# A change to a kernel

A Trainium2 kernel in raw Bass. Each change is traced through the code before it is run; then its result is given, and at the end why.

## The inputs

From the reference program:

~~~python
kernel_name = 'mk_gnn_resnorm_d4_gnn_r64_2d95d7'
~~~

The reference program's inputs, by name, type and shape:

~~~text
x: float32 [100000, 128]
src: int32 [50000]
dst: int32 [50000]
edge_attr_18: float32 [50000, 18]
edge_attr_54: float32 [50000, 54]
edge_weight: float32 [50000]
L0_gnn_W: float32 [256, 128]
L0_gnn_b: float32 [128]
L1_gnn_lin_W: float32 [128, 128]
L1_gnn_lin_b: float32 [128]
L1_gnn_f1_W1: float32 [64, 54]
L1_gnn_f1_W2: float32 [128, 64]
L1_gnn_f2_W1: float32 [64, 18]
L1_gnn_f2_W2: float32 [128, 64]
L1_gnn_conv1_rel_W: float32 [128, 128]
L1_gnn_conv1_rel_b: float32 [128]
L1_gnn_conv1_root_W: float32 [128, 128]
L1_gnn_conv2_rel_W: float32 [128, 128]
L1_gnn_conv2_rel_b: float32 [128]
L1_gnn_conv2_root_W: float32 [128, 128]
L1_gnn_lin1_W: float32 [128, 128]
L1_gnn_lin1_b: float32 [128]
L1_gnn_lin2_W: float32 [128, 128]
L1_gnn_lin2_b: float32 [128]
L1_gnn_cat_W: float32 [128, 256]
L1_gnn_cat_b: float32 [128]
L1_gnn_norm_w: float32 [128]
L1_gnn_norm_b: float32 [128]
L1_gnn_norm_ms: float32 [128]
L1_gnn_lins_W: float32 [3, 128, 128]
L1_gnn_lins_b: float32 [3, 128]
L1_gnn_final_W: float32 [128, 128]
L1_gnn_final_b: float32 [128]
L2_gnn_W: float32 [128, 128]
L2_gnn_b: float32 [128]
L3_gnn_W: float32 [128, 128]
L3_gnn_b: float32 [128]
L3_gnn_gamma: float32 [128]
L3_gnn_beta: float32 [128]
~~~

## The kernel

This version passes the check below. Parts that the changes do not touch are left out, as marked.

~~~python
import concourse.bass as bass
from concourse import mybir
from contextlib import ExitStack
F32 = mybir.dt.float32
BF16 = mybir.dt.bfloat16
I32 = mybir.dt.int32
ALU = mybir.AluOpType
ACT = mybir.ActivationFunctionType
P = 128
H = 128
G = 4
BLK = G * P
# ... lines 13 to 21 left out
DMA = 16
# ... lines 23 to 28 left out
    def sem(name):
        held.append(nc.alloc_semaphore(name=f"{phase}_{name}"))
        return held[-1]
    ctx.callback(clear)
    return sem
class Turn:
    def __init__(self, q, slot, unroll):
        self.q, self.slot, self.unroll = q, slot, unroll
    @property
    def b(self):
        return self.q * self.unroll + self.slot
    @property
    def fixed(self):
        return isinstance(self.q, int)
    def of(self, ring):
        return self.slot % ring
    def round(self, ring):
        return self.q * (self.unroll // ring) + self.slot // ring
    def back(self, lag):
        k = self.slot - lag
        return Turn(self.q + k // self.unroll, k % self.unroll, self.unroll)
    def pair(self):
        return Turn(self.q, self.slot // 2, self.unroll // 2)
    def twice(self, i):
        return Turn(self.q, 2 * self.slot + i, 2 * self.unroll)
    def live(self, n):
        return not self.fixed or 0 <= self.b < n
    def past(self, n):
        return not self.fixed or self.b >= n
# ... lines 58 to 65 left out
def after(eng, sem, count, most=None):
    if isinstance(count, int):
        count = count if most is None else min(count, most)
        if count <= 0:
            return
    eng.wait_ge(sem, count)
def landed(ring, i, parts=1):
    turns = i // ring if isinstance(i, int) else i.round(ring)
    return (turns + 1) * (DMA * parts)
def live(i, n):
    return 0 <= i < n
# ... lines 77 to 82 left out
def load_row_pair(sp, rows, table, m, sem):
    sp.dma_start(rows.rearrange("p h c -> p (h c)"),
                 table[:, 2 * m * BLK:2 * (m + 1) * BLK].broadcast_to([P, 2 * BLK])).then_inc(sem, DMA)
def turn_squares(nc, out, rows):
    return nc.vector.transpose(out, rows.rearrange("p j (c k) -> p c j k", c=4))
def store_squares(sp, table, turned, sem):
    sp.dma_start(table, turned).then_inc(sem, DMA)
def load_squares(sp, turned, table, sem):
# ... lines 91 to 96 stand in the diff
    return bank[:, :, :].rearrange("p j f -> p (j f)")
def to4(row):
    return row[:, :].unsqueeze(1).broadcast_to([P, G, H])
def per_row(v):
    return v.unsqueeze(2).broadcast_to([P, G, H])
def gather(nc, rows, table, idx, sem):
    for j in range(G):
        nc.gpsimd.indirect_dma_start(out=rows[:, j, :], out_offset=None, in_=table,
                                     in_offset=bass.IndirectOffsetOnAxis(ap=idx[:, j:j + 1], axis=0)).then_inc(sem, DMA)
def scatter(nc, table, idx, rows, sem):
    for j in range(G):
        nc.gpsimd.indirect_dma_start(out=table, out_offset=bass.IndirectOffsetOnAxis(ap=idx[:, j:j + 1], axis=0),
                                     in_=rows[:, j, :], in_offset=None, bounds_check=table.shape[0] - 1,
                                     oob_is_err=False).then_inc(sem, DMA)
COUNT, MEAN_OF, SQUARES = range(3)
PARTS = 7
# ... lines 113 to 131 left out
def transpose4(nc, bank, rows, ident):
    for j in range(G):
        i = nc.tensor.transpose(bank[:, j, :], rows[:, j, :], ident[:, :])
    return i
def split_row(nc, s, row3, part, rest, then):
    then(nc.vector.tensor_copy(part[:, :], rest[:, 0, :]))
    then(nc.vector.tensor_tensor(rest[:, 1, :], rest[:, 0, :], part[:, :], ALU.subtract))
    then(nc.vector.tensor_scalar(row3, part[:, :], s["ident"][0:3, 0:1], None, ALU.mult))
    then(nc.vector.tensor_copy(part[:, :], rest[:, 1, :]))
    then(nc.vector.tensor_tensor(rest[:, 0, :], rest[:, 1, :], part[:, :], ALU.subtract))
    then(nc.vector.scalar_tensor_tensor(row3, part[:, :], s["ident"][0:3, 1:2], row3, ALU.mult, ALU.add))
    then(nc.vector.scalar_tensor_tensor(row3, rest[:, 0, :], s["ident"][0:3, 2:3], row3, ALU.mult, ALU.add))
def build(nc, a, out, n_nodes):
    NB = a["x"].shape[0] // BLK
    EB = a["dst_rows"].shape[0] // BLK
# ... lines 147 to 150 left out
    NROWS, EROWS = NB * BLK, EB * BLK
    def dram(name, shape, dt=F32):
        return nc.dram_tensor(name, shape, dt, kind="Internal").ap()
    tab = dict(
# ... lines 155 to 157 left out
        home=dram("home", (NROWS, 1), I32), home_mask=dram("home_mask", (1, NROWS), BF16),
        cont=dram("cont_row", (1, EROWS), BF16), pen=dram("pen_row", (1, EROWS), BF16),
        ends=dram("ends_row", (1, EROWS), BF16), cnt=dram("cnt_row", (1, EROWS)), sdeg=dram("sdeg_rows9", (9, EROWS), BF16))
    with ExitStack() as top:
        def sb(name, shape, dt=F32):
            return top.enter_context(nc.sbuf_tensor(name, shape, dt))
        s = dict(
            src=sb("src_cols", [P, EB * G], I32), dst=sb("dst_cols", [P, EB * G], I32),
            scat=sb("scatter_cols", [P, EB * G], I32), at=sb("edge_row_cols", [P, EB * G], I32),
            home=sb("home_cols", [P, EB * G], I32), node=sb("node_cols", [P, NB, G], I32),
            ew=sb("edge_weight_cols", [P, EB * G]),
            ident=sb("ident", [P, P]), eps=sb("eps", [P, 2]), ones=sb("ones", [1, P]), half=sb("minus_half", [P, 32]),
            w0=sb("w0", [P, 2, H]), wsum=sb("w0_sum", [P, H]), wneg=sb("w0_neg", [P, H]), b0=sb("b0_row", [P, H]),
            lin=sb("lin", [P, H]), A1=sb("A1", [P, H]), R1=sb("R1", [P, H]), A2=sb("A2", [P, H]), R2=sb("R2", [P, H]),
# ... lines 172 to 181 left out
        ring = dict(rows=sb("ring_rows", [P, 8, G, H]), own=sb("ring_own", [P, 8, G, H]), cont=sb("ring_cont", [P, 8, BLK], BF16),
                    home=sb("ring_home", [P, 2, NB // 2, G], I32))
        def arriving(phase, **rings):
            return {m: [nc.alloc_semaphore(name=f"{phase}_{m}{i}") for i in range(n)] for m, n in rings.items()}
        to_edges1 = arriving("edges1", homes_in=4, rows_in=4, own_in=4, cont_in=2, ea_in=4, home_in=2, hT_saved=2)
        h_saved = arriving("edges1", h_saved=4)["h_saved"]
        to_edges2 = arriving("edges2", rows_in=8, own_in=8, cont_in=8)
        with ExitStack() as early:
            def eb(name, shape, dt=F32):
                return early.enter_context(nc.sbuf_tensor(name, shape, dt))
            first = dict(
                x=eb("p_x", [P, 4, G, H]), xs=eb("p_xs", [P, 2, G, H]), xd=eb("p_xd", [P, 2, G, H]),
# ... lines 194 to 207 left out
def setup(nc, a, tab, s, first, arrivals, ring, EB, NB):
    with ExitStack() as ctx:
        def sb(name, shape, dt=F32):
            return ctx.enter_context(nc.sbuf_tensor(name, shape, dt))
        sem = phase_semaphores(nc, ctx, "setup")
        W = EB * G
        NROWS, EROWS = NB * BLK, EB * BLK
# ... lines 215 to 255 left out
        loads = [(s["w0"][:, :, :], a["L0_gnn_W"].rearrange("(s k) o -> k s o", s=2)),
                 (s["lin"][:, :], a["lin_T"]), (s["cat"][:, :, :], a["cat_T"].rearrange("(s k) o -> k s o", s=2)),
# ... lines 258 to 274 left out
        def _(sp):
# ... lines 276 to 291 left out
            sp.dma_start(tab["home"].rearrange("(p r) o -> p (r o)", p=P), rownum[:, :]).then_inc(home_stored, DMA)
# ... lines 293 to 323 left out
        def _(pool):
            nc.gpsimd.memset(f2w1[:, :], 0.0).then_inc(pads_cleared, 1)
            nc.gpsimd.memset(s["ident"][:, :], 0.0).then_inc(consts, 1)
# ... lines 327 to 331 left out
            nc.gpsimd.affine_select(out=s["ident"][:, :], in_=s["ident"][:, :], compare_op=ALU.not_equal, fill=1.0,
# ... lines 333 to 335 left out
            nc.gpsimd.iota(s["node"][:, :, :].rearrange("p (b h) j -> p b (h j)", h=2), pattern=[[2 * BLK, NB // 2], [1, 2 * G]], base=0, channel_multiplier=2 * G)
            nc.gpsimd.memset(s["half"][:, :], -0.5)
# ... lines 338 to 340 left out
            gather(nc, first["xs"][:, 0], a["x"], s["src"][:, 0:G], arrivals["xs_in"][0])
            gather(nc, first["xd"][:, 0], a["x"], s["dst"][:, 0:G], arrivals["xd_in"][0])
        @block.tensor
        def _(pe):
            pe.wait_ge(masks, 5)
            pe.wait_ge(consts, 6)
            nc.tensor.matmul(ps_k[:, 0, :], pre[:, W - 1:W], s["ident"][:, :], start=True, stop=True)
            nc.tensor.matmul(ps_k[:, 1, :], cntA[:, W - 1:W], s["ident"][:, :], start=True, stop=True).then_inc(linked, 1)
# ... lines 349 to 362 left out
            for c in range(4):
                i = nc.tensor.transpose(ps_d[:, c, :], cnt_t[:, c, :], s["ident"][0:KC, 0:KC])
            i.then_inc(cnt_turned, 1)
        @block.vector
        def _(dve):
# ... lines 368 to 371 left out
            nc.vector.tensor_tensor(cont[:, :], dst_r[:, :], prv_r[:, :], ALU.is_equal).then_inc(masks, 1)
# ... lines 373 to 392 left out
            nc.vector.tensor_tensor(same[:, :], s["dst"][:, :], nxt[:, :], ALU.is_equal).then_inc(masks, 1)
# ... lines 394 to 420 left out
def nodes01(nc, a, tab, s, first, arrivals, ring, to_edges1, NB, EB):
    with ExitStack() as ctx:
        def sb(name, shape, dt=F32):
            return ctx.enter_context(nc.sbuf_tensor(name, shape, dt))
        def ps(name):
            return ctx.enter_context(nc.psum_tensor(name, [P, G, P], F32))
        sem = phase_semaphores(nc, ctx, "nodes01", sum(arrivals.values(), []))
        def col(c):
            return s["cols"][:, c:c + 1]
        x, xs, xd, pen = first["x"], first["xs"], first["xd"], first["pen"]
        v, o = sb("p_v", [P, 4, G, H]), sb("p_o", [P, 4, G, H])
        xT, x1T, xx = sb("p_xT", [P, 2, BLK]), sb("p_x1T", [P, 2, BLK]), sb("p_xx", [P, 4, BLK])
# ... lines 433 to 441 left out
        bank_t, bank_o, bank_l, bank_u, bank_h, bank_r, bank_s, bank_e = (ps(f"p_ps{i}") for i in range(8))
# ... lines 443 to 526 left out
        def _(pool):
# ... lines 528 to 539 left out
            def rows_spaced(rows, idx, sem):
# ... lines 541 to 571 left out
                    nc.gpsimd.tensor_tensor(rs[:, q.of(2), lo:hi], guard[:, q.of(2), lo:hi], s["half"][:, lo:hi],
                                            ALU.pow).then_inc(rooted, 1)
# ... lines 574 to 585 left out
        def _(pe):
# ... lines 587 to 594 left out
            def step(t):
                e = t.pair().back(1)
                even = t.slot % 2 == 0
                if t.live(NB):
                    pe.wait_ge(x_in[t.pair().of(2)], landed(2, t.pair()))
                    bank_t_left(t)
                    transpose4(nc, bank_t, x[:, t.of(4)], s["ident"]).then_inc(x_turned, 1)
# ... lines 602 to 615 left out
                if t.live(NB):
                    pe.wait_ge(x_copied, t.b + 1)
                    after(pe, biased, t.b)
                    for j in range(G):
                        i = nc.tensor.matmul(bank_o[:, j, :], xT[:, t.of(2), tile(j)], s["w0"][:, 0, :],
# ... lines 621 to 628 left out
                if n.live(NB):
# ... lines 630 to 634 left out
                    transpose4(nc, bank_t, o[:, n.of(4)], s["ident"]).then_inc(x1_turned, 1)
                if even and e.live(EB):
                    pe.wait_ge(xs_in[e.of(2)], landed(2, e, G))
                    after(pe, scanned, e.b)
                    transpose4(nc, bank_s, xs[:, e.of(2)], s["ident"]).then_inc(s_turned, 1)
# ... lines 640 to 656 left out
                if even and e.live(EB):
                    pe.wait_ge(xd_in[e.of(2)], landed(2, e, G))
# ... lines 659 to 664 left out
                    transpose4(nc, bank_t, xd[:, e.of(2)], s["ident"]).then_inc(xd_turned, 1)
# ... lines 666 to 671 left out
                if n.live(NB):
                    pe.wait_ge(x1_copied, n.b + 1)
                    after(pe, h1_ready, n.b)
                    nc.tensor.matmul(flat(bank_l), s["lin"][:, :], x1T[:, n.of(2), :],
# ... lines 676 to 678 left out
        def _(act):
# ... lines 680 to 683 left out
            def step(t):
                even = t.slot % 2 == 0
                if t.live(NB):
                    act.wait_ge(x_turned, t.b + 1)
                    after(act, product, t.b - 1)
                    nc.scalar.activation(xT[:, t.of(2), :], flat(bank_t), ACT.Copy).then_inc(x_copied, 1)
# ... lines 690 to 693 left out
                if n.live(NB):
                    act.wait_ge(u_done1, n.b + 1)
                    after(act, cat_done, n.b - 1)
                    nc.scalar.activation(h1[:, n.of(2), :], flat(bank_l), ACT.Silu, bias=col(B1)).then_inc(h1_ready, 1)
# ... lines 698 to 703 left out
                if n.live(NB):
                    act.wait_ge(x1_turned, n.b + 1)
                    after(act, lined, n.b - 1)
                    nc.scalar.activation(x1T[:, n.of(2), :], flat(bank_t), ACT.Copy).then_inc(x1_copied, 1)
                n = t.back(2)
                if n.live(NB):
                    q, c = n.pair(), n.slot % 2 * G
                    act.wait_ge(scaled, q.b + 1)
                    if n.past(4):
                        act.wait_ge(saved[q.of(2)], landed(2, q.back(2)))
# ... lines 714 to 716 left out
                e = t.pair().back(1)
                if even and e.live(EB):
                    act.wait_ge(xd_turned, e.b + 1)
                    after(act, e_product, e.b - 1)
                    nc.scalar.activation(xdT[:, e.of(2), :], flat(bank_t), ACT.Copy).then_inc(xd_copied, 1)
                q = t.pair().back(1)
                e = q.back(1)
                if even == (t.fixed and t.b >= NB) and e.live(EB):
                    act.wait_ge(scaled, q.b + 1)
                    if e.past(2):
                        act.wait_ge(e_saved[e.of(2)], landed(2, e.back(2)))
# ... lines 728 to 734 left out
                if n.live(NB):
                    act.wait_ge(lined, n.b + 1)
                    after(act, r0_ready, n.b - 3)
                    nc.scalar.activation(xx[:, n.of(4), :], flat(bank_l), ACT.Silu, bias=col(LIN_B)).then_inc(active, 1)
            staggered(act, FIRST, NB, STEPS, UNROLL, step)
        @block.vector
        def _(dve):
            def residual(i, n):
# ... lines 743 to 746 left out
                elif n.past(4):
                    dve.wait_ge(h_saved[n.pair().of(2)], landed(2, n.pair().back(2)))
                nc.vector.tensor_tensor(hs[i + 1][:, n.of(4 if i == 2 else 2), :], act_out[i][:, :], hs[i][:, n.of(2), :],
                                        ALU.add).then_inc(r_added[i], 1)
            def step(t):
                even = t.slot % 2 == 0
                e = t.pair().back(1)
# ... lines 754 to 759 left out
                n, q = t, t.pair()
                if n.live(NB):
                    c = n.slot % 2 * G
# ... lines 763 to 766 left out
                    dve.wait_ge(x_in[q.of(2)], landed(2, q))
                    nc.vector.scalar_tensor_tensor(v[:, n.of(4)], v[:, n.of(4)], 0.0, x[:, n.of(4)],
                                                   ALU.max, ALU.add).then_inc(summed, 1)
                q = t.pair().back(1)
# ... lines 771 to 777 left out
                n, q = t, t.pair()
                if n.live(NB):
                    c = n.slot % 2 * G
# ... lines 781 to 786 left out
                n = t.pair().back(3)
                if even and n.live(EB):
                    dve.wait_ge(e_applied, n.b + 1)
                    if n.past(2):
                        dve.wait_ge(squares_saved[n.of(2)], landed(2, n.back(2)))
                    turn_squares(nc, oeT[:, n.of(2), :], oe[:, n.of(2)]).then_inc(e_squared, 1)
                if even and e.live(EB):
                    dve.wait_ge(s_turned, e.b + 1)
                    dve.wait_ge(pen_in[e.of(2)], landed(2, e))
                    after(dve, scanned, e.b)
                    after(dve, e_product, e.b - 1)
                    nc.vector.tensor_tensor_scan(run[:, e.of(2), :], pen[:, e.of(2), :], flat(bank_s),
                                                 initial=run[:, 1 - e.of(2), BLK - 1:BLK] if e.past(1) else 0.0,
# ... lines 800 to 805 left out
                if n.live(NB):
# ... lines 807 to 809 left out
                    nc.vector.scalar_tensor_tensor(hs[0][:, n.of(2), :], flat(bank_h), col(CAT_B), xx[:, n.of(4), :],
                                                   ALU.add, ALU.add).then_inc(r0_ready, 1)
                q = t.pair()
                if not even and e.live(EB):
                    dve.wait_ge(e_biased, e.b + 1)
                    dve.wait_ge(xd_in[e.of(2)], landed(2, e, G))
# ... lines 816 to 859 left out
            def step_and_more(t):
                step(t)
                if t.fixed and t.b == LATE:
                    bias_rows(s["b2x3"], s["b2"]).then_inc(b2_split, 1)
                if t.fixed and t.b == LATE + 2:
                    bias_rows(s["b3x3"], s["b3"])
                if t.fixed and t.b == LATE + 4:
                    default_row()
                if t.fixed and t.b == LATE + 6:
                    degrees()
                if t.fixed and t.b == LATE + 8:
# ... lines 871 to 874 left out
def edges1(nc, a, tab, s, ring, to_edges1, h_saved, NB, EB, LAST):
    with ExitStack() as ctx:
        def sb(name, shape, dt=F32):
            return ctx.enter_context(nc.sbuf_tensor(name, shape, dt))
        def ps(name):
            return ctx.enter_context(nc.psum_tensor(name, [P, G, P], F32))
        sem = phase_semaphores(nc, ctx, "edges1", sum(to_edges1.values(), []))
        def col(c):
            return s["cols"][:, c:c + 1]
# ... lines 884 to 890 stand in the diff
        hs = [sb(f"q_r{i}", [P, 2, BLK]) for i in range(3)] + [ring["own"][:, 4:8].rearrange("p r j f -> p r (j f)")]
        act_out = [sb(f"q_s{i}", [P, BLK]) for i in range(3)]
        last = sb("q_last", [P, BLK])
        hn, hm = sb("q_hn", [P, 4, BLK]), sb("q_hm", [P, 2, BLK])
        nmask = sb("q_nmask", [P, 4, BLK], BF16)
        NC = 2
        CB = NB // NC
        home, at_home = ring["home"], sb("q_at_home", [P, NB, G])
# ... lines 899 to 901 left out
        bank_t, bank_l, bank_f1, bank_f2, bank_u1, bank_u2, bank_h, bank_r = (ps(f"q_ps{i}") for i in range(8))
        homes_in, rows_in, own_in, cont_in, ea_in, home_in, hT_saved = (
# ... lines 904 to 909 stand in the diff
             "scanned2", "u_done1", "u_done2", "h1_ready", "h2_ready", "cat_done", "r0_ready", "masked", "e_counted",
             "n_masked", "n_counted"))
        compared, bounded, mask_stored = sem("compared"), sem("bounded"), sem("mask_stored")
        shared, gathered, added = sem("shared"), sem("gathered"), sem("added")
        r_done, r_act, r_added = ([sem(f"{m}{i}") for i in range(3)] for m in ("r_done", "r_act", "r_added"))
        MASK_AT, DENSE_AT, DENSE_LAG = 5, 8, 1
        STEPS = EB + 3
        UNROLL, FIRST, LOOP_TO = 4, 16, EB // 4 * 4
        def dense(t):
            behind = DENSE_AT - DENSE_LAG
# ... lines 920 to 928 stand in the diff
        def _(sp):
            home_v = tab["home"].rearrange("(b p h) o -> p b (h o)", p=P, h=2 * G)
            for c in range(NC):
                sp.dma_start(home[:, c].rearrange("p (b h) j -> p b (h j)", h=2),
                             home_v[:, c * NB // 4:(c + 1) * NB // 4, :]).then_inc(home_in[c], DMA)
            for t in range(EB + 10):
                if t == DENSE_AT:
# ... lines 936 to 942 stand in the diff
                for m in (m.b for m in dense(Turn(t // UNROLL, t % UNROLL, UNROLL))):
                    after(sp, n_masked, 2 * m - 2)
# ... lines 945 to 962 left out
                    load_row_pair(sp, ends[:, e % 4:e % 4 + 2, :], tab["ends"], e // 2, ends_in[e // 2 % 2])
                e = t - 6
# ... lines 965 to 970 stand in the diff
            def pause(j):
                if j == G - 1:
# ... lines 973 to 975 left out
            for t in range(EB + 2):
                if t == MASK_AT + 1:
                    pool.wait_ge(compared, NC)
                    nc.gpsimd.affine_select(out=spare[:, :], in_=at_home[:, NB - 2:NB, :].rearrange("p h j -> p (h j)"), compare_op=ALU.is_ge, fill=0.0,
                                            base=LAST - 1, pattern=[[-1, 2 * G]], channel_multiplier=-2 * G).then_inc(bounded, 1)
                e = t - 2
# ... lines 982 to 988 stand in the diff
                            in_offset=bass.IndirectOffsetOnAxis(ap=s["home"][:, e * G + j:e * G + j + 1], axis=0)).then_inc(
                                rows_in[e % 4], DMA)
                        pause(j)
                if 4 <= t < EB:
                    after(pool, r_act[1], t - 8)
                    for j in range(G):
                        k = t * G + j
                        nc.gpsimd.indirect_dma_start(
                            out=s["home"][:, k:k + 1], out_offset=None, in_=tab["home"],
                            in_offset=bass.IndirectOffsetOnAxis(ap=s["src"][:, k:k + 1], axis=0)).then_inc(
                                homes_in[t % 4], DMA)
                        pause(j)
# ... lines 1001 to 1011 stand in the diff
                    after(pe, r_act[2], n.b)
                    nc.tensor.matmul(flat(bank_r), s["lins"][:, 0, :], hs[0][:, n.of(2), :],
                                     start=True, stop=True).then_inc(r_done[0], 1)
                n = t.back(1)
                if n.live(EB):
                    pe.wait_ge(active_o, n.b + 1)
                    after(pe, h1_ready, n.b)
                    nc.tensor.matmul(flat(bank_u1), s["R1"][:, :], xx[:, n.of(2), :], start=True, stop=False)
                    pe.wait_ge(scanned1, n.b + 1)
# ... lines 1021 to 1029 stand in the diff
                    pe.wait_ge(r_added[0], n.b + 1)
                    nc.tensor.matmul(flat(bank_r), s["lins"][:, 1, :], hs[1][:, n.of(2), :],
                                     start=True, stop=True).then_inc(r_done[1], 1)
                n = t.back(1)
                if n.live(EB):
                    after(pe, h2_ready, n.b)
                    nc.tensor.matmul(flat(bank_u2), s["R2"][:, :], xx[:, n.of(2), :], start=True, stop=False)
# ... lines 1037 to 1039 left out
                if t.live(EB):
                    pe.wait_ge(ea_in[t.of(4)], landed(4, t, 2))
# ... lines 1042 to 1060 left out
                if t.live(EB):
                    pe.wait_ge(own_in[t.of(4)], landed(4, t, 4))
                    pe.wait_ge(active_g, t.b + 1)
                    nc.tensor.matmul(flat(bank_l), s["lin"][:, :], by_row(flat(own[:, t.of(4)])),
                                     start=True, stop=True).then_inc(lined_o, 1)
# ... lines 1066 to 1072 stand in the diff
                                                    s["ident"][:, :])
                        i.then_inc(turned, 1)
            staggered(pe, FIRST, LOOP_TO, STEPS, UNROLL, step)
        @block.scalar
        def _(act):
            def residual(i, n):
                act.wait_ge(r_done[i], n.b + 1)
# ... lines 1080 to 1090 stand in the diff
                n = t.back(1)
                if n.live(EB):
                    act.wait_ge(u_done1, n.b + 1)
                    after(act, cat_done, n.b - 1)
                    nc.scalar.activation(h1[:, n.of(2), :], flat(bank_u1), ACT.Silu, bias=col(B1)).then_inc(h1_ready, 1)
                if t.live(EB):
                    act.wait_ge(lined_g, t.b + 1)
                    after(act, mul2, t.b - 1)
                    nc.scalar.activation(xs[:, t.of(2), :], flat(bank_l), ACT.Silu, bias=col(LIN_B)).then_inc(active_g, 1)
# ... lines 1100 to 1108 left out
                    residual(2, n)
                if t.live(EB):
                    act.wait_ge(lined_o, t.b + 1)
# ... lines 1112 to 1120 stand in the diff
        def _(dve):
            def residual(i, n):
                dve.wait_ge(r_act[i], n.b + 1)
# ... lines 1124 to 1126 left out
                elif n.fixed and n.b == 0:
                    for q in range(2):
                        dve.wait_ge(hT_saved[q], DMA * (NB // 4))
                elif n.past(4):
                    dve.wait_ge(h_saved[n.of(4)], landed(4, n.back(4)))
# ... lines 1132 to 1134 left out
            def mask_pair(m):
                for n in (m.twice(0), m.twice(1)):
                    dve.wait_ge(hn_in[m.of(2)], landed(2, m))
                    dve.wait_ge(nmask_in[m.of(2)], landed(2, m))
# ... lines 1139 to 1154 left out
            def add_parts():
                dve.wait_ge(gathered, PARTS - 1)
                means, squares = s["parts"][:, 0:PARTS - 1, 0], s["parts"][:, 0:PARTS - 1, 1]
                nc.vector.scalar_tensor_tensor(s["spare7"][:, :], means, 1.0, means, ALU.mult, ALU.mult).then_inc(added, 1)
                dve.wait_ge(added, 1)
                nc.vector.tensor_tensor(squares, s["spare7"][:, :], squares, ALU.add).then_inc(added, 1)
# ... lines 1161 to 1170 stand in the diff
                n = t.back(3)
                if n.live(EB):
                    dve.wait_ge(r_added[2], n.b + 1)
                    dve.wait_ge(ends_in[n.pair().of(2)], landed(2, n.pair()))
# ... lines 1175 to 1179 left out
                if t.fixed and t.b in PART_AT:
# ... lines 1181 to 1188 left out
                if t.fixed and t.b == EB + 1:
# ... lines 1190 to 1195 left out
                if t.live(EB):
# ... lines 1197 to 1199 left out
                    nc.vector.tensor_tensor(m1[:, :], flat(bank_f1), xs[:, t.of(2), :], ALU.mult).then_inc(mul1, 1)
                    after(dve, scanned2, t.b)
                    nc.vector.tensor_tensor(m2[:, :], flat(bank_f2), xs[:, t.of(2), :], ALU.mult).then_inc(mul2, 1)
                n = t.back(1)
                if n.live(EB):
                    dve.wait_ge(cat_done, n.b + 1)
                    after(dve, r_done[0], n.b - 1)
# ... lines 1207 to 1212 stand in the diff
                    dve.wait_ge(mul1, t.b + 1)
                    after(dve, u_done1, t.b - 1)
                    nc.vector.tensor_tensor_scan(run1[:, k, :], cont[:, t.of(4), :], m1[:, :],
                                                 initial=run1[:, prev, BLK - 1:BLK] if t.past(1) else 0.0,
                                                 op0=ALU.mult, op1=ALU.add).then_inc(scanned1, 1)
                    dve.wait_ge(mul2, t.b + 1)
                    after(dve, u_done2, t.b - 1)
# ... lines 1220 to 1230 stand in the diff
                    dve.wait_ge(shared, 1)
                    nc.vector.scalar_tensor_tensor(s["shares"][:, 1:2], s["shares"][:, 0:1], -2.0 * share, s["shares"][:, 0:1],
                                                   ALU.add, ALU.mult).then_inc(shared, 1)
                if t.fixed and t.b == MASK_AT - 1:
                    dve.wait_ge(bounded, 1)
                    nc.vector.tensor_copy(at_home[:, NB - 2:NB, :].rearrange("p h j -> p (h j)"), spare[:, :]).then_inc(compared, 1)
            staggered(dve, FIRST, SUM_FROM, STEPS, UNROLL, step)
def nodes23(nc, tab, s, ring, to_edges2, h_saved, NB, EB, LAST):
    with ExitStack() as ctx:
        def sb(name, shape, dt=F32):
            return ctx.enter_context(nc.sbuf_tensor(name, shape, dt))
        def ps(name):
            return [ctx.enter_context(nc.psum_tensor(f"{name}{i}", [P, G, P], F32)) for i in range(2)]
        sem = phase_semaphores(nc, ctx, "nodes23", h_saved)
# ... lines 1245 to 1261 left out
        bank_n, bank_t, bank_o = ps("r_ps_n"), ps("r_ps_t"), ps("r_ps_o")
# ... lines 1263 to 1268 left out
        (normed, summed, squared, e_counted, guarded, rooted, inverted, dis_done, y_ready, turned, copied, product,
         summed2, counted2, scaled2, x3_ready, summed3, counted3, kept) = (sem(m) for m in (
             "normed", "summed", "squared", "e_counted", "guarded", "rooted", "inverted", "dis_done", "y_ready",
             "turned", "copied", "product", "summed2", "counted2", "scaled2", "x3_ready", "summed3", "counted3", "kept"))
# ... lines 1273 to 1323 left out
        def _(pool):
            nc.gpsimd.memset(guard[:, :, :], 1.0).then_inc(cleared, 1)
            nc.gpsimd.memset(zeros3[:, :], 0.0).then_inc(cleared, 1)
            for t in range(TAIL):
                u = t - 1
                if live(u, EB):
# ... lines 1330 to 1332 left out
                    for n in (2 * u, 2 * u + 1):
                        i, c = item(n), n % 2 * G
                        if u >= 3:
                            pool.wait_ge(y_saved[u % 3], landed(3, u - 3))
# ... lines 1337 to 1340 left out
                    if u >= 3:
                        pool.wait_ge(ye_saved[u % 3], landed(3, u - 3))
# ... lines 1343 to 1358 left out
            for b in range(6):
                gather(nc, ring["rows"][:, b], tab["t2"], s["home"][:, b * G:(b + 1) * G], to_edges2["rows_in"][b])
        @block.tensor
        def _(pe):
            pe.wait_ge(shifted, 1)
            nc.tensor.matmul(bank_row[:, :], tv3[:, :], s["fin"][:, :], start=True, stop=True).then_inc(row_product, 1)
            def norm(i):
                pe.wait_ge((he_in if i % 3 == 2 else h_in)[i // 3 % 2], landed(2, i // 3))
# ... lines 1367 to 1381 left out
            def layer2_turn(n):
                pe.wait_ge(y_ready, item(n) + 1)
                after(pe, copied, n - 1)
                transpose4(nc, bank_t[n % 2], y[:, item(n) % 9], s["ident"]).then_inc(turned, 1)
            def layer2(n):
                pe.wait_ge(copied, n + 1)
# ... lines 1388 to 1411 left out
        def _(act):
            act.wait_ge(chain, 5)
            nc.scalar.activation(c1(SD), c1(V2), ACT.Sqrt, bias=s["eps"][:, 0:1]).then_inc(std_done, 1)
            def square(t, c):
# ... lines 1416 to 1422 left out
                i_sq.then_inc(squared, 1)
            def layer2_copy(n):
                act.wait_ge(turned, n + 1)
                after(act, product, n - 3)
                nc.scalar.activation(yT[:, n % 4, :], flat(bank_t[n % 2]), ACT.Copy).then_inc(copied, 1)
            def layer2_apply(n):
                u, c = n // 2, n % 2 * G
                act.wait_ge(scaled2, u + 1)
                if n >= 4:
                    act.wait_ge(x3_saved[u % 2], landed(2, u - 2))
# ... lines 1433 to 1454 left out
        def _(dve):
# ... lines 1456 to 1460 left out
            means, squares = s["parts"][:, PARTS - 1, 0:1], s["parts"][:, PARTS - 1, 1:2]
            then(part_of_stats(nc, s, PARTS - 1))
            then(nc.vector.scalar_tensor_tensor(squares, means, means, squares, ALU.mult, ALU.add))
# ... lines 1464 to 1481 left out
            def sum_up(i):
                dve.wait_ge(normed, i + 1)
                dve.wait_ge((xe_in if i % 3 == 2 else x_in)[i // 3 % 2], landed(2, i // 3))
# ... lines 1485 to 1513 left out
            for t in range(ROUNDS + 1):
# ... lines 1515 to 1545 left out
                if t < ROUNDS:
# ... lines 1547 to 1554 left out
                    if t < EB:
                        dve.wait_ge(squared, 2 * t + 2)
# ... lines 1557 to 1560 left out
def default_half(nc, dve, x3, rs3, u, at, x3_in, o_ready, defaulted, s):
    m = u.pair()
    dve.wait_ge(x3_in[m.of(4)], landed(4, m))
# ... lines 1564 to 1567 left out
def default_half_out(nc, act, o, x3, rs3, u, o_saved, defaulted, o_ready, s):
    m = u.pair()
    act.wait_ge(defaulted, u.b + 1)
    if m.past(4):
        act.wait_ge(o_saved[m.of(4)], landed(4, m.back(4)))
# ... lines 1573 to 1577 left out
def edges2(nc, tab, s, ring, to_edges2, out, NB, EB):
    with ExitStack() as ctx:
        def sb(name, shape, dt=F32):
            return ctx.enter_context(nc.sbuf_tensor(name, shape, dt))
        def ps(name):
            return [ctx.enter_context(nc.psum_tensor(f"{name}{i}", [P, G, P], F32)) for i in range(4)]
        sem = phase_semaphores(nc, ctx, "edges2", sum(to_edges2.values(), []))
        RING, UNROLL, FIRST, LOOP_TO = 8, 8, 16, EB // 8 * 8
# ... lines 1586 to 1588 left out
        rows, own, cont, sdeg = ring["rows"], ring["own"], ring["cont"], sb("t_sdeg", [9 * G, 8, P], BF16)
# ... lines 1590 to 1596 left out
        rows_in, own_in, cont_in = to_edges2["rows_in"], to_edges2["own_in"], to_edges2["cont_in"]
# ... lines 1598 to 1610 left out
        def _(sp):
            def pair(tile, m):
                return tile[:, m % 4].rearrange("p (h j) f -> p h (j f)", h=2)
            for m in range(4):
                sp.dma_start(pair(x3, m), x3_v[m]).then_inc(x3_in[m], DMA)
            for t in range(EB + TO_STORE):
# ... lines 1617 to 1627 left out
                if t % 2 == 0 and 4 <= m < EB // 2:
                    after(sp, default_ready, 2 * (m - 4) + 2)
                    sp.dma_start(pair(x3, m), x3_v[m]).then_inc(x3_in[m % 4], DMA)
                m = (t - 5) // 2
                if t % 2 == 1 and live(m, EB // 2):
                    sp.wait_ge(default_ready, 2 * m + 2)
                    sp.dma_start(default_v[m], pair(default_o, m)).then_inc(default_saved[m % 4], DMA)
# ... lines 1635 to 1647 left out
        def _(pe):
            def step(t):
                e = t.back(TO_PRODUCT)
                if e.live(EB):
                    pe.wait_ge(sdeg_in[e.of(8)], landed(8, e))
# ... lines 1653 to 1660 left out
                if t.live(EB):
                    pe.wait_ge(added, t.b + 1)
                    after(pe, scanned, t.b - 3)
                    transpose4(nc, bank_s[t.of(4)], both[:, t.of(4)], s["ident"]).then_inc(turned, 1)
            staggered(pe, FIRST, LOOP_TO, EB + TO_PRODUCT, UNROLL, step)
        @block.scalar
        def _(act):
            def step(t):
# ... lines 1669 to 1674 left out
                if e.live(EB):
                    act.wait_ge(own_in[e.of(8)], landed(8, e))
# ... lines 1677 to 1683 left out
                if e.live(EB):
                    act.wait_ge(scaled, e.b + 1)
                    if e.past(4):
                        act.wait_ge(saved[e.of(4)], landed(4, e.back(4)))
# ... lines 1688 to 1693 left out
        def _(dve):
            def step(t):
                if t.live(EB):
                    dve.wait_ge(rows_in[t.of(RING)], landed(RING, t, G))
                    dve.wait_ge(own_in[t.of(8)], landed(8, t))
                    after(dve, turned, t.b - 3)
                    nc.vector.tensor_tensor(both[:, t.of(4)], rows[:, t.of(RING)], own[:, t.of(8)], ALU.add).then_inc(added, 1)
# ... lines 1701 to 1708 left out
                if e.live(EB):
                    dve.wait_ge(turned, e.b + 1)
                    dve.wait_ge(cont_in[e.of(8)], landed(8, e))
# ... lines 1712 to 1753 left out
def edges3(nc, tab, s, out, NB, EB, LAST):
    with ExitStack() as ctx:
        def sb(name, shape, dt=F32):
            return ctx.enter_context(nc.sbuf_tensor(name, shape, dt))
        def ps(name):
            return [ctx.enter_context(nc.psum_tensor(f"{name}{i}", [P, G, P], F32)) for i in range(4)]
        sem = phase_semaphores(nc, ctx, "edges3")
        RING, UNROLL, FIRST = 4, 8, 16
# ... lines 1762 to 1767 left out
        rows, weighted = sb("u_rows", [P, RING, G, H]), sb("u_weighted", [P, 4, G, H])
# ... lines 1769 to 1775 left out
        rows_in = [sem(f"rows_in{i}") for i in range(RING)]
# ... lines 1777 to 1791 left out
        def _(sp):
            def pair(tile, m):
                return tile[:, m % 4].rearrange("p (h j) f -> p h (j f)", h=2)
            for m in range(4):
                sp.dma_start(pair(x3, m), x3_v[DONE + m]).then_inc(x3_in[m], DMA)
            for t in range(-2, EB + TO_SUM):
# ... lines 1798 to 1802 left out
                if t % 2 == 1 and 4 <= m < NP - DONE:
                    sp.wait_ge(o_ready, 2 * (m - 4) + 2)
                    sp.dma_start(pair(x3, m), x3_v[DONE + m]).then_inc(x3_in[m % 4], DMA)
                m = (t + 1) // 2
                if t % 2 == 1 and live(m, NP - DONE):
                    sp.wait_ge(o_ready, 2 * m + 2)
                    if DONE + m == NP - 1:
                        sp.dma_start(o_last, pair(o, m)[0:LAST // (2 * G)]).then_inc(o_saved[m % 4], DMA)
                    else:
                        sp.dma_start(o_v[DONE + m], pair(o, m)).then_inc(o_saved[m % 4], DMA)
# ... lines 1813 to 1817 left out
                if live(e, EB):
                    after(sp, appliedA, e - 3)
                    sp.wait_ge(y_saved[e % 4], landed(4, e))
# ... lines 1821 to 1841 left out
        def _(pe):
            def step(t):
# ... lines 1844 to 1853 left out
                if t.live(EB):
                    pe.wait_ge(weighed, t.b + 1)
                    after(pe, scanned, t.b - 3)
                    transpose4(nc, bank_s[t.of(4)], weighted[:, t.of(4)], s["ident"]).then_inc(turned, 1)
            staggered(pe, FIRST, EB // 4 * 4, EB + TO_PRODUCT, UNROLL, step)
        @block.scalar
        def _(act):
            def step(t, fill, drain):
                e = t.back(TO_COPY)
                if fill and e.live(EB):
                    act.wait_ge(product, e.b + 1)
                    if e.past(4):
                        act.wait_ge(y_saved[e.of(4)], landed(4, e.back(4)))
                    nc.scalar.activation(yo[:, e.of(4)].rearrange("p j f -> p (j f)"), flat(bank_o[e.of(4)]),
                                         ACT.Copy).then_inc(y_copied, 1)
# ... lines 1869 to 1884 left out
                if drain and e.live(EB):
                    act.wait_ge(scaledB, e.b + 1)
                    if e.past(4):
                        act.wait_ge(scattered[e.of(4)], landed(4, e.back(4), G))
# ... lines 1889 to 1896 left out
        def _(dve):
            def step(t, fill, drain):
                if fill and t.live(EB):
                    dve.wait_ge(rows_in[t.of(RING)], landed(RING, t, G))
# ... lines 1901 to 1904 left out
                if drain and e.live(EB):
                    k = e.of(2)
                    dve.wait_ge(y_in[e.of(4)], landed(4, e))
# ... lines 1908 to 1920 left out
                if fill and e.live(EB):
                    dve.wait_ge(turned, e.b + 1)
                    dve.wait_ge(cont_in[e.of(4)], landed(4, e))
# ... lines 1924 to 1941 left out
                if drain and e.live(EB):
# ... lines 1943 to 1948 left out
                    dve.wait_ge(own_in[e.of(4)], landed(4, e))
# ... lines 1950 to 2000 left out
~~~

## The check

Each version is built for the chip and then run in the instruction-level simulator with its race detector on. The run must end, and the outputs must be finite and agree with the reference within bounds. A version can fail by a data race, a semaphore race, a deadlock, NaN or inf, wrong values, a read of memory that it has not written, or a refusal by the build. The simulator fills memory that was never written with NaN and refuses most reads of bytes that still belong to an earlier tile.

## Change 1, to the kernel above

~~~diff
--- before.py
+++ after.py
@@ -91,6 +91,12 @@
     for c in range(4):
         sp.dma_start(turned[32 * c:32 * (c + 1)].rearrange("k (r f) -> k r f", r=4),
                      table.rearrange("(r k) (c f) -> c k r f", r=4, c=4)[c]).then_inc(sem, DMA)
+def swap_groups(sp, across, turned, sem):
+    for a in range(4):
+        for c in range(4):
+            sp.dma_start(across[32 * c:32 * (c + 1), a], turned[32 * a:32 * (a + 1), c]).then_inc(sem, DMA)
+def by_column(across):
+    return across.rearrange("p a (j i) -> p j a i", j=G)
 def by_row(turned):
     return turned.rearrange("p (r j i) -> p j r i", r=4, j=G)
 def flat(bank):
@@ -884,7 +890,8 @@
         rows, own = ring["rows"][:, 0:4], ring["rows"][:, 4:8]
         ea = ring["own"]
         cont, ends = ring["cont"], sb("q_ends", [P, 4, BLK], BF16)
-        xT, xs, xx = sb("q_xT", [P, 2, BLK]), sb("q_xs", [P, 2, BLK]), sb("q_xx", [P, 2, BLK])
+        squares, xT = sb("q_squares", [P, 2, 4, 2, P]), sb("q_xT", [P, 2, 4, 2, P])
+        xs, xx = sb("q_xs", [P, 2, BLK]), sb("q_xx", [P, 2, BLK])
         m1, m2 = sb("q_m1", [P, BLK]), sb("q_m2", [P, BLK])
         run1, run2 = sb("q_run1", [P, 2, BLK]), sb("q_run2", [P, 2, BLK])
         h1, h2 = sb("q_h1", [P, 2, BLK]), sb("q_h2", [P, 2, BLK])
@@ -904,6 +911,7 @@
             to_edges1[m] for m in ("homes_in", "rows_in", "own_in", "cont_in", "ea_in", "home_in", "hT_saved"))
         ends_in = [sem(f"ends_in{i}") for i in range(2)]
         hn_in, nmask_in = ([sem(f"{m}{i}") for i in range(2)] for m in ("hn_in", "nmask_in"))
+        squared, xT_in = sem("squared"), [sem(f"xT_in{i}") for i in range(2)]
         (turned, copied, lined_g, lined_o, active_g, active_o, f_ready, mul1, mul2, scanned1, scanned2, u_done1, u_done2,
          h1_ready, h2_ready, cat_done, r0_ready, masked, e_counted, n_masked, n_counted) = (sem(m) for m in (
              "turned", "copied", "lined_g", "lined_o", "active_g", "active_o", "f_ready", "mul1", "mul2", "scanned1",
@@ -920,9 +928,7 @@
             if t.fixed and t.b < DENSE_AT + behind:
                 return [Turn(m // UNROLL, m % UNROLL, UNROLL) for m in (2 * (t.b - DENSE_AT), 2 * (t.b - DENSE_AT) + 1) if m >= 0]
             return [t.back(DENSE_LAG)] if t.back(DENSE_LAG).live(EB) else []
-        def turned_before(t):
-            b = t if isinstance(t, int) else t.b
-            return b + (2 if not isinstance(b, int) or b > MASK_AT else 0)
+        TURN_AHEAD = 3
         idle, paused = sb("q_idle", [P, 8]), sem("paused")
         block = ctx.enter_context(nc.Block())
         @block.sync
@@ -936,7 +942,7 @@
                     for q in range(2):
                         sp.wait_ge(hT_saved[q], DMA * (NB // 4))
                 if t == MASK_AT + 2:
-                    sp.wait_ge(copied, MASK_AT + 3)
+                    sp.wait_ge(copied, 2)
                     sp.dma_start(tab["home_mask"].rearrange("o (c q p) -> (o q) c p", q=MC, p=P),
                                  mask16[:, :, :]).then_inc(mask_stored, DMA)
                     sp.wait_ge(mask_stored, DMA)
@@ -965,6 +971,11 @@
                 if live(e, EB):
                     sp.wait_ge(r_added[2], e + 1)
                     sp.dma_start(tab["eT"][e], hs[3][:, e % 4, :]).then_inc(h_saved[e % 4], DMA)
+                if t % 2 == 0 and live(t, EB):
+                    q = t // 2
+                    sp.wait_ge(squared, t + 2)
+                    after(sp, lined_g, t - 2)
+                    swap_groups(sp, xT[:, q % 2], squares[:, q % 2], xT_in[q % 2])
         @block.gpsimd
         def _(pool):
             pauses = [0]
@@ -982,7 +993,7 @@
                 if e >= 2 and live(e, EB):
                     pool.wait_ge(homes_in[e % 4], landed(4, e, G))
                     if e >= 4:
-                        pool.wait_ge(turned, turned_before(e - 4) + 1)
+                        pool.wait_ge(squared, e - 3)
                     for j in range(G):
                         nc.gpsimd.indirect_dma_start(
                             out=rows[:, e % 4, j, :], out_offset=None, in_=tab["t1"],
@@ -1001,11 +1012,6 @@
         @block.tensor
         def _(pe):
             def step(t):
-                before = turned_before(t)
-                if t.live(EB):
-                    pe.wait_ge(rows_in[t.of(4)], landed(4, t, G))
-                    after(pe, copied, before)
-                    transpose4(nc, bank_t, rows[:, t.of(4)], s["ident"]).then_inc(turned, 1)
                 n = t.back(2)
                 if n.live(EB):
                     pe.wait_ge(r0_ready, n.b + 1)
@@ -1021,9 +1027,10 @@
                     nc.tensor.matmul(flat(bank_u1), s["A1"][:, :], run1[:, n.of(2), :],
                                      start=False, stop=True).then_inc(u_done1, 1)
                 if t.live(EB):
-                    pe.wait_ge(copied, before + 1)
+                    q = t.pair()
+                    pe.wait_ge(xT_in[q.of(2)], landed(2, q, 16))
                     after(pe, active_o, t.b)
-                    nc.tensor.matmul(flat(bank_l), s["lin"][:, :], xT[:, t.of(2), :],
+                    nc.tensor.matmul(flat(bank_l), s["lin"][:, :], by_column(xT[:, q.of(2), :, t.slot % 2]),
                                      start=True, stop=True).then_inc(lined_g, 1)
                 n = t.back(2)
                 if n.live(EB):
@@ -1066,7 +1073,7 @@
                 if t.fixed and t.b == MASK_AT:
                     pe.wait_ge(compared, NC + 1)
                     for half, chunks in enumerate((range(0, 4), range(4, 7))):
-                        pe.wait_ge(copied, before + 1 + half)
+                        after(pe, copied, half)
                         for c in chunks:
                             i = nc.tensor.transpose(bank_t[0:MC, c % 4, :],
                                                     at_home[:, :, :].rearrange("p b j -> p (b j)")[:, c * MC:(c + 1) * MC],
@@ -1080,11 +1087,6 @@
                 after(act, r_added[i], n.b)
                 nc.scalar.activation(act_out[i][:, :], flat(bank_r), ACT.Silu, bias=col(LS0 + i)).then_inc(r_act[i], 1)
             def step(t):
-                before = turned_before(t)
-                if t.live(EB):
-                    act.wait_ge(turned, before + 1)
-                    after(act, lined_g, t.b - 1)
-                    nc.scalar.activation(xT[:, t.of(2), :], flat(bank_t), ACT.Copy).then_inc(copied, 1)
                 n = t.back(2)
                 if n.live(EB):
                     residual(0, n)
@@ -1112,9 +1114,9 @@
                     after(act, r0_ready, t.b - 1)
                     nc.scalar.activation(xx[:, t.of(2), :], flat(bank_l), ACT.Silu, bias=col(LIN_B)).then_inc(active_o, 1)
                 if t.fixed and t.b == MASK_AT:
-                    act.wait_ge(turned, before + 2)
+                    act.wait_ge(turned, 1)
                     nc.scalar.activation(mask16[:, 0:4, :], bank_t[0:MC, 0:4, :], ACT.Copy).then_inc(copied, 1)
-                    act.wait_ge(turned, before + 3)
+                    act.wait_ge(turned, 2)
                     nc.scalar.activation(mask16[:, 4:7, :], bank_t[0:MC, 0:3, :], ACT.Copy).then_inc(copied, 1)
             staggered(act, FIRST, LOOP_TO, STEPS, UNROLL, step)
         @block.vector
@@ -1161,10 +1163,23 @@
                 dve.wait_ge(added, 2)
                 nc.vector.tensor_reduce(s["sums"][:, :], s["parts"][:, 0:PARTS - 1, :].rearrange("p i k -> p k i"),
                                         mybir.AxisListType.X, ALU.add).then_inc(added, 1)
+            def turn(e):
+                q = e.pair()
+                dve.wait_ge(rows_in[e.of(4)], landed(4, e, G))
+                if e.past(4):
+                    dve.wait_ge(xT_in[q.of(2)], landed(2, q.back(2), 16))
+                turn_squares(nc, squares[:, q.of(2), :, e.slot % 2].rearrange("p c (j i) -> p c j i", j=G),
+                             rows[:, e.of(4)]).then_inc(squared, 1)
             def step(t):
                 n = t.back(3)
                 if n.live(EB):
                     residual(2, n)
+                if t.fixed and t.b == 0:
+                    for b in range(2):
+                        turn(t.back(-b))
+                e = t.back(-TURN_AHEAD)
+                if e.past(4) and e.live(EB):
+                    turn(e)
                 n = t.back(2)
                 if n.live(EB):
                     residual(0, n)
@@ -1207,6 +1222,9 @@
                     after(dve, r_added[0], n.b - 1)
                     nc.vector.scalar_tensor_tensor(hs[0][:, n.of(2), :], flat(bank_h), col(CAT_B), xx[:, n.of(2), :],
                                                    ALU.add, ALU.add).then_inc(r0_ready, 1)
+                if t.fixed and t.b == 0:
+                    for b in range(2, TURN_AHEAD + 1):
+                        turn(t.back(-b))
                 if t.live(EB):
                     dve.wait_ge(cont_in[t.pair().of(2)], landed(2, t.pair()))
                     k, prev = t.of(2), 1 - t.of(2)
@@ -1220,11 +1238,11 @@
                     nc.vector.tensor_tensor_scan(run2[:, k, :], cont[:, t.of(4), :], m2[:, :],
                                                  initial=run2[:, prev, BLK - 1:BLK] if t.past(1) else 0.0,
                                                  op0=ALU.mult, op1=ALU.add).then_inc(scanned2, 1)
-                if t.fixed and t.b < 2:
-                    c = t.b
-                    dve.wait_ge(home_in[c], DMA)
-                    nc.vector.tensor_tensor(at_home[:, c * CB:(c + 1) * CB, :], home[:, c],
-                                            s["node"][:, c * CB:(c + 1) * CB, :], ALU.is_equal).then_inc(compared, 1)
+                if t.fixed and t.b == 0:
+                    for c in range(NC):
+                        dve.wait_ge(home_in[c], DMA)
+                        nc.vector.tensor_tensor(at_home[:, c * CB:(c + 1) * CB, :], home[:, c],
+                                                s["node"][:, c * CB:(c + 1) * CB, :], ALU.is_equal).then_inc(compared, 1)
                 if t.fixed and t.b == 2:
                     share = share_of_all(NB, EB, LAST)
                     nc.vector.tensor_scalar(s["shares"][:, 0:1], col(NORM_MS), share, None, ALU.mult).then_inc(shared, 1)
~~~

### Trace

1. Hunks in order.
- Helpers: `swap_groups` (16 DMAs per call) and `by_column`.
- Buffers: `squares` and `xT` become [P,2,4,2,P] fp32, 8 KiB each (xT was 4 KiB).
- Semaphores: `squared`, `xT_in[0..1]`; `turned_before` goes, `TURN_AHEAD = 3` comes.
- SP: the mask store waits `copied` 2; swaps are issued on even t.
- Pool: the rows gather waits `squared, e - 3`.
- PE: row transposes go; lined_g reads xT through `by_column`; the mask transposes use `after(pe, copied, half)`.
- ACT: the xT copy goes; mask waits become `turned` 1 and 2.
- DVE: `turn(e)`, called at step 0 for 0..3 and afterwards for t+3; the second `compared` write moves from step 1 to step 0.

2. Layout. `turn_squares` reads rows as p c j k and transposes 32x32 blocks, so squares[32a+k, c, 32j+i] = rows[32a+i, j, 32c+k]. The Trainium skill says a VectorE transpose works only in 32x32 blocks, which fits. The swap copies turned[32a:32a+32, c] to across[32c:32c+32, a], both [32,2,128]. Hence xT[32c+k, a, 32j+i] holds feature 32c+k of row (j, 32a+i). `"p a (j i) -> p j a i"` gives column 128j+32a+i, the flat order of 512 that bank_l expects. The block's place in the pair, `slot % 2`, is the same in writer and reader. The values are right.

3. Operand rules. The transpose input is the same view that oe already uses; the output has steps 256, 32, 1, and (j i) merge. The matmul moving operand has steps 32, 256, 1, with the rank of `by_row`. Partitions come from dim 0 in every operand. The DMA sides are 32 partitions with contiguous 256-element runs. The growth is 12 KiB; the edges1 buffers printed plus 40 KiB of ring are about 125 KiB, but `s` is partly unseen, so no total is formed.

4. xT_in counts. Sixteen DMAs of 16 make 256 per pair; `landed(2, q, 16)` is (q.q+1)*256 since the pair's unroll is 2 and its slot//2 is 0. Pairs 0 and 1 wait 256 on sems 0 and 1; pairs 2 and 3 wait 512. Could pair 2's increments meet a wait meant for pair 0? SP's swap at t=4 waits `lined_g` 2, so PE's waits for blocks 0 and 1 are over. It also waits `squared` 6, after DVE's own waits in turns 4 and 5. Neither wait can be met by the later increments.

5. Reuse. squares slot 0 is rewritten by turn(4), which waits xT_in[0] >= 256, meaning all 16 reads of pair 0 have finished. xT slot 0 is rewritten after lined_g >= t-2 = 2, blocks 0 and 1 consumed. rows slot e%4 is regathered after `squared >= e-3`, so turn(e-4) is complete; for e=4 that is squared 1. RAW on rows is closed by `rows_in[e.of(4)], landed(4, e, G)`, and on squares by SP's `squared, t + 2`.

6. Start-up. DVE step 0 turns 0 and 1; SP t=0 waits squared 2 and swaps; PE step 0 gets 256. DVE then does m1, m2, turns 2 and 3, and scans. Rows 2 and 3 come at Pool iterations 4 and 5, before its `compared` wait. At iteration 6 Pool waits `compared` 2 before gathering rows 4, which turn(4) needs at DVE step 1. With the old placement (second increment at the end of step 1) this would be a cycle; the move to step 0 breaks it. `home_in` is loaded ahead of SP's loop.

7. Mask at 5. DVE step 4 takes `bounded` and raises compared to 3. PE step 5 transposes four chunks (turned 1), ACT copies (copied 1), PE waits copied 1 and writes bank_t again, ACT waits turned 2 and makes copied 2. SP t=7 waits copied 2; its swap for blocks 6 and 7 went out at t=6. The `lined_g` wait of the next swap, t=8, needs PE only as far as step 5, which uses pair 2.

8. Steady state, t=20. SP waits r_added[2] >= 15 (DVE step 17), squared 22 (turn(21), early in DVE step 18) and lined_g 18 (PE step 17). PE needs pair 10 at step 20. DVE turn(22) at step 19 waits for pair 9, swapped at SP t=18. Pool's rows 22 at iteration 24 need squared 19, given at step 15; its home waits, r_act[1] >= t-8, are older still. No cycle shows.

9. Does the dense phase hold SP back from a swap? At t=14, m=12 and 13, so SP waits `n_masked` 24, pairs 0..11. Pairs 10 and 11 belong to dense(13); DVE step 13 uses xT pair 6, swapped at SP t=12, which needs only n_masked 16. If DVE runs dense(t) in step t, this closes; that call is left out, as are SP's own loads in 945 to 962.

10. Removed waits. PE lost `copied`, which also ordered it after ACT's previous step. The `active_o, t.b` wait before bank_l still gives that; r_done[0] has `r_act[2]`, and u1 has `active_o` and `h1_ready`. ACT lost `turned` and a lined_g lag; its remaining writes carry their own `cat_done`, `mul2`, `r0_ready` and `r_added` waits. bank_t is left, as printed, only to the masks.

11. Loop and tail. Within the loop, turn(t+3) reaches SUM_FROM+2 and must stay below EB; SUM_FROM is left out, though it is distinct from LOOP_TO. At t=EB-4 the last turn is EB-1, and `e.live(EB)` stops the rest. The last SP swap, t=EB-2, waits squared EB. PE waits for every swap before the phase ends.

12. Weighing. The printed lines close layout, counts, reuse and start-up. The riskiest new access is DVE's rewrite of squares while swaps read it, closed by `dve.wait_ge(xT_in[q.of(2)], landed(2, q.back(2), 16))`. The residual risk is a cycle through unseen SP or dense lines, then a loop bound past EB. The forecast is a pass.

Verdict before the run: it passes the check (chance of passing: 77 in 100).

### Result

The version passed the check. It also gave the right result on a Trainium2 chip.

## Why change 1 passed

A near version deadlocked:

~~~text
DeadlockException: Deadlock detected!
simulate(): machine quiescent with 12 timeline(s) still parked — deadlock:
  Core 0: DVE waits for PL, PL waits for DVE.
  The program has branches, so an instruction said to be still to come may never run.
  Core 0: DVE is stuck at I-15092 (EventSemaphore, just before kernel.py:87): edges1_rows_in0 (Sem104) is 64 and must be >= 128. PL I-10873 (DMACopy, kernel.py:998) would add 16, but comes 3 instructions after I-10868, where PL is stuck; 95 more instructions would add to it.
[cut]
~~~

From that version to this one:

~~~diff
--- before.py
+++ after.py
@@ -1239,9 +1239,9 @@
                                                  initial=run2[:, prev, BLK - 1:BLK] if t.past(1) else 0.0,
                                                  op0=ALU.mult, op1=ALU.add).then_inc(scanned2, 1)
-                if t.fixed and t.b < 2:
-                    c = t.b
-                    dve.wait_ge(home_in[c], DMA)
-                    nc.vector.tensor_tensor(at_home[:, c * CB:(c + 1) * CB, :], home[:, c],
-                                            s["node"][:, c * CB:(c + 1) * CB, :], ALU.is_equal).then_inc(compared, 1)
+                if t.fixed and t.b == 0:
+                    for c in range(NC):
+                        dve.wait_ge(home_in[c], DMA)
+                        nc.vector.tensor_tensor(at_home[:, c * CB:(c + 1) * CB, :], home[:, c],
+                                                s["node"][:, c * CB:(c + 1) * CB, :], ALU.is_equal).then_inc(compared, 1)
                 if t.fixed and t.b == 2:
                     share = share_of_all(NB, EB, LAST)
~~~

The weakest point is the start of DVE's lookahead. `TURN_AHEAD = 3` makes DVE call `turn(4)` early in step 1, where it waits `landed(4, e, G)` = (1+1)*16*4 = 128 on `rows_in[0]`. Pool gathers rows 4 at t = 6 (`e = t - 2`), but in that same iteration it first executes `pool.wait_ge(compared, NC)`, with NC = 2.

With the new loop under `if t.fixed and t.b == 0:`, both `compared` increments come at the end of step 0, ahead of `turn(4)` in DVE's order, so Pool can pass. `home_in` is fed by DMAs that SP issues before its loop.

The near version gave the second increment under `t.b < 2`, at the end of step 1, behind `turn(4)`. Its message shows the result: DVE parked with edges1_rows_in0 at 64, needing 128, and PL parked shortly before a DMACopy that would add 16. The part of the message shown does not name the semaphore of PL's stop at I-10868, but the two versions differ only in where DVE waits `home_in` and raises `compared`, and the one that raises it before `turn(4)` passed.

The deciding rule comes from the code: an increment placed behind a wait in one engine's order cannot release the engine that feeds that wait. Before the change DVE had no `turn`; only PE waited on `rows_in`, for block t itself, so step 1 needed no rows 4.

The trace in hindsight. Step 6 decided it: it named `turn(4)`, the `compared` wait and the cycle under the old placement, which is what the near version's message fits.

Step 8 is false where it says Pool's home waits "are older still" than squared 19 from step 15. Before rows 22 at iteration 24, Pool passes iteration 23's `after(pool, r_act[1], t - 8)`, which needs 15, so block 14. PE forms `r_done[1]` for that block at step 16 (`t.back(2)`). This still precedes `turn(22)` in step 19, so no cycle follows.

Steps 9 and 11 rested on left-out lines: DVE's dense call and `SUM_FROM`. The passing run settles those doubts, and the open space total of step 3, for these inputs.

To carry over. When an engine is made to wait several blocks ahead, list what the producer of those blocks waits for on its way there, and check that every increment the waiting engine owes it comes earlier in that engine's own order.
